# A change to a kernel

A Trainium2 kernel in raw Bass. Each change is traced through the code before it is run; then its result is given, and at the end why.

## The inputs

From the reference program:

~~~python
kernel_name = 'mk_recurrent_d1_jaxref_r8_f9bd36'
~~~

The reference program's inputs, by name, type and shape:

~~~text
L0_attn_x: float32 [1, 2048, 128]
L0_attn_w_qkv: float32 [3072, 128]
L0_attn_w_fproj: float32 [64, 32]
L0_attn_b_fproj: float32 [64]
L0_attn_w_out: float32 [128, 1024]
L0_attn_b_out: float32 [128]
L0_ffn_router_w: float32 [128, 64]
L0_ffn_router_b: float32 [64]
L0_ffn_w1: float32 [64, 128, 32]
L0_ffn_b1: float32 [64, 32]
L0_ffn_w2: float32 [64, 32, 128]
L0_ffn_b2: float32 [64, 128]
L0_ffn_sw1: float32 [2, 128, 256]
L0_ffn_sb1: float32 [2, 256]
L0_ffn_sw2: float32 [2, 256, 128]
L0_ffn_sb2: float32 [2, 128]
~~~

## The kernel

This version passes the check below. Parts that the changes do not touch are left out, as marked.

~~~python
from contextlib import ExitStack
import numpy as np
import concourse.bass as bass
from concourse import mybir
F32 = mybir.dt.float32
F32R = mybir.dt.float32r
F16 = mybir.dt.float16
U32 = mybir.dt.uint32
ALU = mybir.AluOpType
ACT = mybir.ActivationFunctionType
AX = mybir.AxisListType
RMAX = bass.bass_isa.ReduceOp.absmax
P = 128
N = 2048
D = 128
NT = N // P
H = 16
DH = 64
PAIRS = H // 2
QC = 512
NQ = N // QC
QT = QC // P
STEPS = N // (2 * P)
UNITS = 2 * NQ
PAIR_STEPS = UNITS * STEPS
PF = 4
KC = N // 512
LEAD = 3
WCOLS = 5 * DH
E = 64
TOPK = 8
HID = 2560
NB = HID // P
NBR = 2048 // P
EPS = 1e-5
SCALE = DH ** -0.5
VW = 2 * DH + 2
OW = 2 * DH + 1
DMA = 16
MOVES = 18
MAX_AT = 2
PROJ_AT = (0, 3, 7, 9)
ROT_AT = (1, 5, 8, 11)
V_AT = (15, 23)
SPLIT_AT = 24
def dve_low(L):
    return 512 if 2 <= L % (NQ * STEPS) < 17 else 384
# ... lines 48 to 69 left out
PRE = head_items() + max_items(0) + [("turn_max", 0)] + max_items(1)[:2 * (STEPS - MAX_AT)]
A1 = len(PRE) + sum(len(items(0, s, False)) for s in range(STEPS))
AP = sum(len(items(U, s, False)) for U in range(1, UNITS + 1) for s in range(STEPS))
def program(nc, x, w_head, wqkv_all, wf, bf, four, cos, sin, w_out, b_out, rw, rb, w1, b1, w2, b2, sb2,
            expand, eye, out):
    ctx = ExitStack()
    with ctx:
        def sb(name, shape, dt, where=ctx):
            return where.enter_context(nc.sbuf_tensor(name, shape, dt))
        def sem(name):
            return ctx.enter_context(nc.semaphore(name))
        gate = sb("gate", [P, NT, D], F32)
        xh16 = sb("xh16", [P, N], F16)
        xl16 = sb("xl16", [P, N], F16)
        cos_sb = sb("cos_sb", [P, N], F32)
        sin_sb = sb("sin_sb", [P, N], F32)
        fenc = sb("fenc", [P, N], F32)
        eye_sb = sb("eye_sb", [P, P], F32)
        bout_sb = sb("bout_sb", [P, D], F32)
        wmax = sb("wmax", [P, 4], F32)
        early = ExitStack()
        x_sb = sb("x_sb", [P, NT, D], F32, early)
        xn = sb("xn", [P, NT, D], F32, early)
        x_hi = sb("x_hi", [P, N], F32R, early)
        x_lo = sb("x_lo", [P, N], F32R, early)
        stats = sb("stats", [P, NT, 6], F32, early)
        mv = sb("mv", [P, NT, 2], F32, early)
        rs = sb("rs", [P, 4, NT], F32, early)
        wqkv_sb = sb("wqkv_sb", [P, 3 * H * DH], F32, early)
        four_sb = sb("four_sb", [32, N], F32, early)
        wf_sb = sb("wf_sb", [32, P], F32, early)
        bf_sb = sb("bf_sb", [P, 1], F32, early)
        rw_sb = sb("rw_sb", [P, E], F32, early)
        rw_hi = sb("rw_hi", [P, E], F32R, early)
        rw_lo = sb("rw_lo", [P, E], F32R, early)
        rb_sb = sb("rb_sb", [P, E], F32, early)
        logit = sb("logit", [P, NT, E], F32, early)
# ... lines 107 to 110 left out
        cwt = sb("cwt", [P, NT, 2, E], F32, early)
        cw = sb("cw", [P, N], F32R, early)
        ex_in = sb("ex_in", [P, NBR, P], F32, early)
        ex = sb("ex", [P, NBR, P], F32R, early)
        w1_sb = sb("w1_sb", [P, HID], F32, early)
        w1_hi = sb("w1_hi", [P, HID], F32R, early)
        w1_lo = sb("w1_lo", [P, HID], F32R, early)
        b1_sb = sb("b1_sb", [P, NB], F32, early)
        w2_sb = sb("w2_sb", [P, NB, D], F32, early)
        b2_sb = sb("b2_sb", [P, D], F32, early)
        b2_hi = sb("b2_hi", [P, D], F32R, early)
        b2_lo = sb("b2_lo", [P, D], F32R, early)
        sb2_sb = sb("sb2_sb", [P, 2], F32, early)
        sb2_sum = sb("sb2_sum", [P, 1], F32, early)
        act_h = sb("act_h", [P, 2, 512], F32, early)
        hid = sb("hid", [P, 2, 512], F32, early)
        gate_t = sb("gate_t", [P, 512], F32, early)
        early.close()
# ... lines 129 to 153 left out
        ps_s = ctx.enter_context(nc.psum_tensor("ps_s", [P, 2, 2, 512], F32))
        ps_a = ctx.enter_context(nc.psum_tensor("ps_a", [P, 2, 512], F32))
        ps_o = ctx.enter_context(nc.psum_tensor("ps_o", [P, 2, 512], F32))
        ld_again = sem("ld_again")
        ld_x, ld_mlp, ld_pos = sem("ld_x"), sem("ld_mlp"), sem("ld_pos")
        dve_seq = sem("dve_seq")
        var_ready, std_ready = sem("var_ready"), sem("std_ready")
        xn_ready, xt_ready, x_split = sem("xn_ready"), sem("xt_ready"), sem("x_split")
        fenc_ready = sem("fenc_ready")
        wmax_ready, wvall_ready = sem("wmax_ready"), sem("wvall_ready")
        logit_ready, shifted, exps = sem("logit_ready"), sem("shifted"), sem("exps")
        cw_tok, cw_turned, cw_ready = sem("cw_tok"), sem("cw_turned"), sem("cw_ready")
        h_ready, c_ready, sil_ready = sem("h_ready"), sem("c_ready"), sem("sil_ready")
        hid_ready, y_done = sem("hid_ready"), sem("y_done")
        gate_sil, gate_turned, gate_done = sem("gate_sil"), sem("gate_turned"), sem("gate_done")
        w_loaded, w_high, w_split = sem("w_loaded"), sem("w_high"), sem("w_split")
# ... lines 170 to 179 left out
        MLP_LOADS = 13
# ... lines 181 to 184 left out
        def _(sp):
            sp.dma_start(x_sb[:], x[0].rearrange("(t p) d -> p t d", p=P)).then_inc(ld_x, DMA)
            sp.dma_start(eye_sb[:], eye).then_inc(ld_x, DMA)
            for dst, src in ((rw_sb, rw), (rb_sb, rb), (wf_sb, wf), (bf_sb, bf), (four_sb, four),
                             (wqkv_sb, wqkv_all), (w1_sb, w1), (b1_sb, b1), (ex_in, expand), (w2_sb, w2),
                             (b2_sb, b2), (sb2_sb, sb2), (bout_sb, b_out)):
                sp.dma_start(dst[:], src).then_inc(ld_mlp, DMA)
            sp.dma_start(cos_sb[:], cos).then_inc(ld_pos, DMA)
            sp.dma_start(sin_sb[:], sin).then_inc(ld_pos, DMA)
            sp.wait_ge(gate_done, 4)
            sp.dma_start(w_in[:], w_head[0]).then_inc(w_loaded, DMA)
            def move(first, end, a, chunks):
                sp.wait_ge(lo_done, chunks + end)
                c = slice(first * 512, end * 512)
                for dst, src, p0 in ((qm1[a][0:DH, c], qk_hi, 0), (qm1[a][DH:P, c], qk_lo, 0),
                                     (km1[a][0:DH, c], qk_hi, DH), (km1[a][DH:P, c], qk_hi, DH),
                                     (qm2[a][0:DH, c], qk_hi, 0), (km2[a][0:DH, c], qk_lo, DH)):
                    sp.dma_start(dst.bitcast(F32), src[p0:p0 + DH, c].bitcast(F32)).then_inc(moved, DMA)
            def max_row(U, consumed):
                a, qc = (U // NQ) % 2, U % NQ
                sp.wait_ge(aux_free, consumed)
                for part in range(2):
                    sp.dma_start(qm2[a][DH + part:DH + part + 1, qc * QC:(qc + 1) * QC].bitcast(F32)
# ... lines 208 to 244 left out
            sp.wait_ge(pl_dve, PAIRS * PAIR_STEPS)
            sp.wait_ge(pl_pool, PAIRS * PAIR_STEPS)
            sp.dma_start(x_again, x[0].rearrange("(t p) d -> p t d", p=P)).then_inc(ld_again, DMA)
            for c in range(NQ):
                sp.wait_ge(fin, c + 1)
                sp.dma_start(out_v[:, QT * c:QT * c + QT, :], o_sb[:, QT * c:QT * c + QT, :]).then_inc(stored, DMA)
            sp.wait_ge(stored, NQ * DMA)
        @block.tensor
        def _(pe):
            mm = nc.tensor.matmul
            def mm3(dst, s_hi, s_lo, m_hi, m_lo, start=True, stop=True):
                mm(dst, s_hi, m_hi, start=start, stop=False)
                mm(dst, s_lo, m_hi, start=False, stop=False)
                return mm(dst, s_hi, m_lo, start=False, stop=stop)
            pe.wait_ge(ld_x, 2 * DMA)
            for c in range(4):
                pe.wait_ge(xn_ready, c + 1)
                for i in range(4):
                    last = nc.tensor.transpose(ps_s[:, c // 2, c % 2, i * P:(i + 1) * P], xn[:, 4 * c + i, :], eye_sb[:])
                last.then_inc(xt_ready, 1)
            pe.wait_ge(x_split, 4)
            pe.wait_ge(ld_mlp, MLP_LOADS * DMA)
            for c in range(4):
                mm(ps_s[:, c // 2, c % 2, :], wf_sb[:], four_sb[:, c * 512:(c + 1) * 512], start=True, stop=True)\
                    .then_inc(fenc_ready, 1)
            pe.wait_ge(dve_seq, 1)
            for i in range(NT):
                dst = ps_o[:, i // 8, (i % 8) * E:(i % 8 + 1) * E]
# ... lines 273 to 276 left out
            pe.wait_ge(cw_tok, 1)
            for c in range(4):
                if c >= 2:
                    pe.wait_ge(cw_ready, c - 1)
                for i in range(4):
                    last = nc.tensor.transpose(ps_a[:, c % 2, i * P:(i + 1) * P], cwt[:, 4 * c + i, :, :], eye_sb[:])
                last.then_inc(cw_turned, 1)
            pe.wait_ge(cw_ready, 4)
            with pe.Fori(0, 4) as tc:
                tok = bass.ts(tc, 512)
                def down(j):
                    if j < NBR:
                        pe.wait_ge(hid_ready, tc * NBR + (j + 1))
                    else:
                        pe.wait_ge(sil_ready, tc * NB + (j + 1))
                    mm(ps_o[:, 0, :], w2_sb[:, j, :], hid[:, j % 2, :], start=False, stop=(j == NB - 1))\
                        .then_inc(y_done, 1)
                mm(ps_o[:, 0, :], b2_hi[:], cw[:, tok], start=True, stop=False)
                mm(ps_o[:, 0, :], b2_lo[:], cw[:, tok], start=False, stop=False)
                for j in range(NB):
                    if j >= 2:
                        pe.wait_ge(sil_ready, tc * NB + (j - 1))
                    c = slice(j * P, (j + 1) * P)
                    mm3(ps_s[:, j % 2, 0, :], w1_hi[:, c], w1_lo[:, c], x_hi[:, tok], x_lo[:, tok]).then_inc(h_ready, 1)
                    if j < NBR:
                        mm(ps_s[:, j % 2, 1, :], ex[:, j, :], cw[:, tok], start=True, stop=True).then_inc(c_ready, 1)
                    if j >= 1:
                        down(j - 1)
                down(NB - 1)
                pe.wait_ge(gate_sil, tc + 1)
                for i in range(4):
                    last = nc.tensor.transpose(ps_a[:, 0, i * P:(i + 1) * P], gate_t[:, i * P:(i + 1) * P], eye_sb[:])
                last.then_inc(gate_turned, 1)
            pe.wait_ge(gate_done, 4)
            def aux(it, k, g, hn, wo_count, turned):
                kind, bank = it[0], k % 2
                dst = ps_a[:, bank, :]
                if k >= 2:
                    pe.wait_ge(aux_free, k - 1 + AP * g)
                if kind == "max":
                    _, U, qt, kc = it
                    a, qc = (U // NQ) % 2, U % NQ
                    if qc == 0 and qt == 0 and kc == 0:
                        pe.wait_ge(moved, DMA * MOVES * (U // NQ + 1) + 2 * DMA * MOVES * g)
                    q0 = qc * QC + qt * P
                    last = mm(dst, qm1[a][:, q0:q0 + P], km1[a][:, kc * 512:(kc + 1) * 512], start=True, stop=True)
                elif kind == "turn_max":
                    U = it[1]
                    pe.wait_ge(max_ready, U + 1 + UNITS * g)
                    last = mm(ps_a[0:QT, bank, 0:P], max_n[:, U % 2, :], eye_sb[:], start=True, stop=True)
                elif kind in ("proj", "rot"):
                    if it == ("proj", 0):
                        pe.wait_ge(w_split, hn + 1)
                    w = slice(0, P) if kind == "proj" else slice(P, 2 * P)
                    t = slice(it[1] * 512, (it[1] + 1) * 512)
                    last = mm3(dst, w_hi[:, w], w_lo[:, w], xh16[:, t], xl16[:, t])
                elif kind == "v":
                    for i in range(8):
                        t = slice((8 * it[1] + i) * P, (8 * it[1] + i + 1) * P)
                        last = mm3(dst[:, i * DH:(i + 1) * DH], xh16[:, t], xl16[:, t], w_hi[:, 2 * P:], w_lo[:, 2 * P:])
                elif kind == "turn_o":
                    pe.wait_ge(o_ready, NQ + it[1] + 1 + UNITS * g)
                    for i in range(QT):
                        last = nc.tensor.transpose(dst[:, i * P:(i + 1) * P], o_sb[:, QT * it[1] + i, :], eye_sb[:])
                else:
                    pe.wait_ge(aux_free, turned + AP * g)
                    pe.wait_ge(wo_loaded, wo_count)
                    for i in range(QT):
                        last = mm(dst[:, i * P:(i + 1) * P], ot_sb[:, i * P:(i + 1) * P], wo_sb[:], start=True, stop=True)
                last.then_inc(aux_ready, 1)
            def scores(L, i, g):
                U = L // STEPS
# ... lines 349 to 361 left out
            def times_v(L, n, g):
                U = L // STEPS
# ... lines 364 to 385 left out
            def unit(U, g, k, last):
                turned = 0
                for s in range(STEPS):
                    L = U * STEPS + s
# ... lines 390 to 421 left out
        def _(act):
            act.wait_ge(var_ready, 1)
            nc.scalar.activation(rs[:, 1, :], rs[:, 0, :], ACT.Sqrt).then_inc(std_ready, 1)
            act.wait_ge(shifted, 1)
            nc.scalar.activation(prob[:], logit[:], ACT.Exp).then_inc(exps, 1)
            act.wait_ge(cw_ready, 4)
            with act.Fori(0, 4) as tc:
                for j in range(NB):
                    act.wait_ge(h_ready, tc * NB + (j + 1))
                    if j < NBR:
                        if j >= 2:
                            act.wait_ge(hid_ready, tc * NBR + (j - 1))
                        dst = act_h[:, j % 2, :]
                    else:
                        act.wait_ge(y_done, tc * NB + (j - 1))
                        dst = hid[:, j % 2, :]
                    nc.scalar.activation(dst, ps_s[:, j % 2, 0, :], ACT.Silu, bias=b1_sb[:, j:j + 1]).then_inc(sil_ready, 1)
                act.wait_ge(y_done, tc * NB + NB)
                nc.scalar.activation(gate_t[:], ps_o[:, 0, :], ACT.Silu, bias=sb2_sum[:, 0:1]).then_inc(gate_sil, 1)
            act.wait_ge(gate_done, 4)
            def exp_step(L, g):
                act.wait_ge(s_ready, L + 1 + PAIR_STEPS * g)
                if L >= PF:
                    act.wait_ge(pl_dve, L - PF + 1 + PAIR_STEPS * g)
                    act.wait_ge(pl_pool, L - PF + 1 + PAIR_STEPS * g)
                if L >= 4:
                    act.wait_ge(pv_done, L - 3 + PAIR_STEPS * g)
                nc.scalar.activation(pf[:, L % PF, :].rearrange("p (i q) -> p i q", i=2), ps_s[:, L % 2, :, :],
                                     ACT.Exp, scale=SCALE)
                nc.scalar.activation(ph[:, L % 4, :].rearrange("p (i q) -> p i q", i=2), ps_s[:, L % 2, :, :],
                                     ACT.Exp, scale=SCALE).then_inc(probs_ready, 1)
            def high_part(c, hn, first):
                if c == 0 and not first:
                    act.wait_ge(moved, DMA * MOVES * hn)
# ... lines 456 to 462 left out
            def unit(U, g, last):
                for s in range(STEPS):
                    L = U * STEPS + s
# ... lines 466 to 484 left out
        def _(dve):
            V = nc.vector
            seq = [0]
            def link(ins):
                seq[0] += 1
                ins.then_inc(dve_seq, 1)
                dve.wait_ge(dve_seq, seq[0])
            dve.wait_ge(ld_mlp, MLP_LOADS * DMA)
            V.tensor_copy(rw_hi[:], rw_sb[:]).then_inc(w_high, 1)
            dve.wait_ge(w_high, 1)
            link(V.tensor_tensor(rw_lo[:], rw_sb[:], rw_hi[:].bitcast(F32), ALU.subtract))
            dve.wait_ge(ld_x, 2 * DMA)
            for i in range(NT):
                st = V.bn_stats(stats[:, i, :], x_sb[:, i, :])
# ... lines 499 to 501 left out
            link(st)
            V.tensor_scalar(rs[:, 0, :], mv[:, :, 1], EPS, None, ALU.add).then_inc(var_ready, 1)
            dve.wait_ge(std_ready, 1)
            link(V.reciprocal(rs[:, 2, :], rs[:, 1, :]))
# ... lines 506 to 509 left out
            for i in range(NT):
                ins = V.tensor_scalar(xn[:, i, :], x_sb[:, i, :], mv[:, i, 0:1], rs[:, 1, i:i + 1], ALU.subtract, ALU.mult)
                if i % 4 == 3:
                    ins.then_inc(xn_ready, 1)
            for c in range(4):
                dve.wait_ge(xt_ready, c + 1)
                t = slice(c * 512, (c + 1) * 512)
                link(V.tensor_copy(x_hi[:, t], ps_s[:, c // 2, c % 2, :]))
                V.tensor_tensor(x_lo[:, t], ps_s[:, c // 2, c % 2, :], x_hi[:, t].bitcast(F32), ALU.subtract)
                link(V.tensor_copy(xh16[:, t], ps_s[:, c // 2, c % 2, :]))
                V.tensor_tensor(xl16[:, t], ps_s[:, c // 2, c % 2, :], xh16[:, t], ALU.subtract).then_inc(x_split, 1)
            link(V.tensor_copy(w1_hi[:], w1_sb[:]))
            V.tensor_tensor(w1_lo[:], w1_sb[:], w1_hi[:].bitcast(F32), ALU.subtract)
            V.tensor_copy(ex[:], ex_in[:])
            link(V.tensor_copy(b2_hi[:], b2_sb[:]))
            V.tensor_tensor(b2_lo[:], b2_sb[:], b2_hi[:].bitcast(F32), ALU.subtract)
            V.tensor_tensor(sb2_sum[:], sb2_sb[:, 0:1], sb2_sb[:, 1:2], ALU.add)
            for c in range(4):
                dve.wait_ge(fenc_ready, c + 1)
                V.tensor_scalar(fenc[:, c * 512:(c + 1) * 512], ps_s[:, c // 2, c % 2, :], bf_sb[:, 0:1], None, ALU.add)
            V.tensor_reduce(wmax[:, 0:1], wqkv_sb[:], AX.X, ALU.max, apply_absolute_value=True).then_inc(wmax_ready, 1)
            dve.wait_ge(logit_ready, 1)
            for b in range(2):
                ins = V.tensor_tensor(logit[:, 8 * b:8 * b + 8, :], ps_o[:, b, :].rearrange("p (t e) -> p t e", t=8),
# ... lines 534 to 551 left out
            for i in range(2):
                ins = V.tensor_tensor(cwt[:, :, i, :], logit[:], rstat[:, 4, :].unsqueeze(2).to_broadcast([P, NT, E]), ALU.mult)
            ins.then_inc(cw_tok, 1)
            for c in range(4):
                dve.wait_ge(cw_turned, c + 1)
                t = slice(c * 512, (c + 1) * 512)
                link(V.tensor_copy(cw[:, t], ps_a[:, c % 2, :]))
                V.tensor_tensor(cw[E:, t], ps_a[E:, c % 2, :], cw[E:, t].bitcast(F32), ALU.subtract).then_inc(cw_ready, 1)
            with dve.Fori(0, 4) as tc:
                for j in range(NBR):
                    dve.wait_ge(sil_ready, tc * NB + (j + 1))
                    dve.wait_ge(c_ready, tc * NBR + (j + 1))
                    if j >= 2:
                        dve.wait_ge(y_done, tc * NB + (j - 1))
                    V.tensor_tensor(hid[:, j % 2, :], ps_s[:, j % 2, 1, :], act_h[:, j % 2, :], ALU.mult)\
                        .then_inc(hid_ready, 1)
                dve.wait_ge(gate_turned, tc + 1)
                V.tensor_copy(gate[:, bass.ts(tc, 4), :], ps_a[:, 0, :].rearrange("p (t d) -> p t d", t=4))\
                    .then_inc(gate_done, 1)
            dve.wait_ge(gate_done, 4)
            dve.wait_ge(ld_pos, 2 * DMA)
            dve.wait_ge(wvall_ready, 1)
# ... lines 574 to 577 left out
            def split_weights(hn):
                dve.wait_ge(w_loaded, DMA * (hn + 1))
                V.tensor_scalar(w_hi[:], w_in[:], wmax[:, 3:4], None, ALU.mult).then_inc(w_high, 1)
                dve.wait_ge(w_high, hn + 2)
                V.scalar_tensor_tensor(out=w_lo[:], in0=w_in[:], scalar=wmax[:, 3:4], in1=w_hi[:],
                                       op0=ALU.mult, op1=ALU.subtract).then_inc(w_split, 1)
            def combine_max(U, g, k):
                dve.wait_ge(aux_free, k)
                V.tensor_reduce(max_n[:, U % 2, :], max_p[:, U % 2, :, :], AX.X, ALU.max, negate=True).then_inc(max_ready, 1)
            def low_probs(L, g):
                dve.wait_ge(probs_ready, L + 1 + PAIR_STEPS * g)
                c = slice(0, dve_low(L))
                V.tensor_tensor(pl[:, L % 4, c], pf[:, L % PF, c], ph[:, L % 4, c], ALU.subtract).then_inc(pl_dve, 1)
            def aux(it, k, g, hn, first, vpar):
                kind = it[0]
# ... lines 593 to 597 left out
                elif kind == "turn_max":
                    U = it[1]
# ... lines 600 to 631 left out
            def unit(U, g, k, last):
                hd = U // NQ
                hn = hd + 1 + 2 * g
                for s in range(STEPS):
                    L = U * STEPS + s
# ... lines 637 to 671 left out
            for it in (("turn_o", NQ - 1), ("out_proj", NQ - 1)):
                aux(it, k, PAIRS - 1, 0, False, 0)
                k += 1
            dve.wait_ge(ld_again, DMA)
            dve.wait_ge(aux_free, k + AP * (PAIRS - 1))
            for c in range(NQ):
# ... lines 678 to 681 left out
                link(V.tensor_tensor(s_acc[:, t, :], s_acc[:, t, :], gate[:, t, :], ALU.mult))
                V.tensor_tensor(o_sb[:, t, :], s_acc[:, t, :], x_again[:, t, :], ALU.add).then_inc(fin, 1)
        @block.gpsimd
        def _(pool):
            G = nc.gpsimd
            pool.wait_ge(wmax_ready, 1)
            G.partition_all_reduce(wmax[:, 1:2], wmax[:, 0:1], P, RMAX).then_inc(wvall_ready, 1)
            pool.wait_ge(wvall_ready, 1)
            pool.wait_ge(gate_done, 4)
            for a in range(2):
                G.memset(km2[a][DH:DH + 2, :].bitcast(F32), 1.0).then_inc(const_ready, 1)
                pool.wait_ge(const_ready, 2 * a + 1)
                G.memset(v_sb[a][:, :, DH:DH + 1], 1.0).then_inc(const_ready, 1)
                pool.wait_ge(const_ready, 2 * a + 2)
            def rope_add(c, hn, k):
                pool.wait_ge(aux_free, k)
                G.tensor_tensor(turn2[:, c % 2, :], turn2[:, c % 2, :], fenc[:, c * 512:(c + 1) * 512], ALU.add).then_inc(rope_a, 1)
                pool.wait_ge(rope_a, 4 * hn + c + 1)
                G.tensor_tensor(turn1[:, c % 2, :], turn1[:, c % 2, :], turn2[:, c % 2, :], ALU.add).then_inc(rope_sum, 1)
            def low_part(c, hn):
                pool.wait_ge(hi_done, 4 * hn + c + 1)
                G.tensor_tensor(qk_lo[:, c * 512:(c + 1) * 512], turn1[:, c % 2, :],
                                qk_hi[:, c * 512:(c + 1) * 512].bitcast(F32), ALU.subtract).then_inc(lo_done, 1)
# ... lines 705 to 718 left out
            def unit(U, g, k, last):
# ... lines 720 to 723 left out
                for s in range(STEPS):
                    L = U * STEPS + s
# ... lines 726 to 759 left out
def constants():
    freqs = (10000.0 ** (-np.arange(0, DH, 2, dtype=np.float64) / DH)).astype(np.float32)
    pos = np.arange(N, dtype=np.float32)[:, None]
    ang = (pos * freqs).astype(np.float64)
    cos = np.repeat(np.cos(ang), 2, axis=1).T.astype(np.float32)
    sin = np.repeat(np.sin(ang), 2, axis=1).T.astype(np.float32)
    sin[:DH // 2] *= -1
    ff = (pos * np.arange(1, 17, dtype=np.float32)).astype(np.float64)
    four = np.concatenate([np.sin(ff), np.cos(ff)], axis=1).T.astype(np.float32)
    expand = np.zeros((P, NBR, P), np.float32)
    for j in range(NBR):
        for c in range(P):
            expand[4 * j + c // 32, j, c] = expand[E + 4 * j + c // 32, j, c] = 1
    return {"cos": np.concatenate([cos, cos]), "sin": np.concatenate([sin, sin]), "four": four,
            "expand": expand, "eye": np.eye(P, dtype=np.float32)}
def kernel(**inputs):
# ... lines 776 to 783 left out
    w1 = _np.concatenate([i["ffn_w1"].transpose(1, 0, 2).reshape(D, -1), i["ffn_sw1"].transpose(1, 0, 2).reshape(D, -1)], axis=1)
    b1 = _np.concatenate([i["ffn_b1"].reshape(-1), i["ffn_sb1"].reshape(-1)]).reshape(NB, P).T
    w2 = _np.concatenate([i["ffn_w2"].reshape(-1, D), i["ffn_sw2"].reshape(-1, D)]).reshape(NB, P, D).transpose(1, 0, 2)
    wf = i["attn_w_fproj"].T
    bf = i["attn_b_fproj"][:, None]
    c = constants()
    arrays = {
# ... lines 791 to 793 left out
        "b_out": _np.tile(i["attn_b_out"], (P, 1)), "rw": i["ffn_router_w"],
        "rb": _np.tile(i["ffn_router_b"], (P, 1)), "w1": w1, "b1": b1, "w2": w2,
# ... lines 796 to 799 left out
    args = [nc.dram_tensor(k, v.shape, _mybir.dt.from_np(v.dtype), kind="ExternalInput").ap() for k, v in arrays.items()]
    args.append(nc.dram_tensor("out", (1, N, D), _mybir.dt.float32, kind="ExternalOutput").ap())
# ... lines 802 to 805 left out
~~~

## The check

Each version is built for the chip and then run in the instruction-level simulator with its race detector on. The run must end, and the outputs must be finite and agree with the reference within bounds. A version can fail by a data race, a semaphore race, a deadlock, NaN or inf, wrong values, a read of memory that it has not written, or a refusal by the build. The simulator fills memory that was never written with NaN and refuses most reads of bytes that still belong to an earlier tile. The race detector takes semaphore waits and drains, with what follows from them, as order. Queue order serves between TensorE's matmuls and transposes, except in the row-tile case below; on another engine it does not order a compute instruction's write after an earlier compute instruction's read, whatever the distance. It also counts as data races, when nothing orders them, two engines on one PSUM bank and 32-partition quadrant, reads included; two matmuls from different row tiles of one tiling mode into one bank and quadrant; and two Pool instructions in which different Q7 cores both read or both write the same 16 partitions, the cores being counted from each operand's start partition. A wait on an engine's compute instruction covers its earlier compute instructions. Most reads of SBUF or PSUM bytes last written under another tensor's name are refused, padding included.

## Change 1, to the kernel above

~~~diff
--- before.py
+++ after.py
@@ -32,6 +32,9 @@
 HID = 2560
 NB = HID // P
 NBR = 2048 // P
+NBS = NB - NBR
+SHARED = NQ * NBS
+DOWN = 3
 EPS = 1e-5
 SCALE = DH ** -0.5
 VW = 2 * DH + 2
@@ -88,15 +91,11 @@
         bout_sb = sb("bout_sb", [P, D], F32)
         wmax = sb("wmax", [P, 4], F32)
         early = ExitStack()
-        x_sb = sb("x_sb", [P, NT, D], F32, early)
-        xn = sb("xn", [P, NT, D], F32, early)
         x_hi = sb("x_hi", [P, N], F32R, early)
         x_lo = sb("x_lo", [P, N], F32R, early)
         stats = sb("stats", [P, NT, 6], F32, early)
         mv = sb("mv", [P, NT, 2], F32, early)
         rs = sb("rs", [P, 4, NT], F32, early)
-        wqkv_sb = sb("wqkv_sb", [P, 3 * H * DH], F32, early)
-        four_sb = sb("four_sb", [32, N], F32, early)
         wf_sb = sb("wf_sb", [32, P], F32, early)
         bf_sb = sb("bf_sb", [P, 1], F32, early)
         rw_sb = sb("rw_sb", [P, E], F32, early)
@@ -108,23 +107,32 @@
         rest = sb("rest", [P, NT, E], F32, early)
         top = sb("top", [P, NT, TOPK], F32, early)
         rstat = sb("rstat", [P, 5, NT], F32, early)
-        cwt = sb("cwt", [P, NT, 2, E], F32, early)
         cw = sb("cw", [P, N], F32R, early)
-        ex_in = sb("ex_in", [P, NBR, P], F32, early)
         ex = sb("ex", [P, NBR, P], F32R, early)
-        w1_sb = sb("w1_sb", [P, HID], F32, early)
         w1_hi = sb("w1_hi", [P, HID], F32R, early)
         w1_lo = sb("w1_lo", [P, HID], F32R, early)
         b1_sb = sb("b1_sb", [P, NB], F32, early)
-        w2_sb = sb("w2_sb", [P, NB, D], F32, early)
+        w2_hi = sb("w2_hi", [P, HID], F32R, early)
+        w2_lo = sb("w2_lo", [P, HID], F32R, early)
         b2_sb = sb("b2_sb", [P, D], F32, early)
         b2_hi = sb("b2_hi", [P, D], F32R, early)
         b2_lo = sb("b2_lo", [P, D], F32R, early)
         sb2_sb = sb("sb2_sb", [P, 2], F32, early)
         sb2_sum = sb("sb2_sum", [P, 1], F32, early)
-        act_h = sb("act_h", [P, 2, 512], F32, early)
-        hid = sb("hid", [P, 2, 512], F32, early)
+        with ExitStack() as over:
+            ex_in = sb("ex_in", [P, NBR, P], F32, over)
+        hid = sb("hid", [P, 4, 512], F32, early)
         gate_t = sb("gate_t", [P, 512], F32, early)
+        with ExitStack() as over:
+            four_sb = sb("four_sb", [32, N], F32, over)
+        cwt = sb("cwt", [P, NT, 2, E], F32, early)
+        with ExitStack() as over:
+            xn = sb("xn", [P, NT, D], F32, over)
+            w1_sb = sb("w1_sb", [P, HID], F32, over)
+            w2_sb = sb("w2_sb", [P, HID], F32, over)
+        hid_hi = sb("hid_hi", [P, 4, 512], F32R, early)
+        hid_lo = sb("hid_lo", [P, 4, 512], F32R, early)
+        wqkv_sb = sb("wqkv_sb", [P, 3 * H * DH], F32, early)
         early.close()
         qm1 = [sb(f"qm1_{a}", [P, N], F32R) for a in range(2)]
         km1 = [sb(f"km1_{a}", [P, N], F32R) for a in range(2)]
@@ -152,19 +160,28 @@
         ot_sb = sb("ot_sb", [P, QC], F32)
         s_acc = sb("s_acc", [P, NT, D], F32)
         ps_s = ctx.enter_context(nc.psum_tensor("ps_s", [P, 2, 2, 512], F32))
+        with ExitStack() as over:
+            ps_y = over.enter_context(nc.psum_tensor("ps_y", [P, N], F32))
         ps_a = ctx.enter_context(nc.psum_tensor("ps_a", [P, 2, 512], F32))
         ps_o = ctx.enter_context(nc.psum_tensor("ps_o", [P, 2, 512], F32))
         ld_again = sem("ld_again")
-        ld_x, ld_mlp, ld_pos = sem("ld_x"), sem("ld_mlp"), sem("ld_pos")
+        ld_x = [sem(f"ld_x{c}") for c in range(4)]
+        ld_eye, ld_small, ld_w1, ld_w2, ld_ex = sem("ld_eye"), sem("ld_small"), sem("ld_w1"), sem("ld_w2"), sem("ld_ex")
+        ld_pos, ld_wqkv = sem("ld_pos"), sem("ld_wqkv")
         dve_seq = sem("dve_seq")
         var_ready, std_ready = sem("var_ready"), sem("std_ready")
-        xn_ready, xt_ready, x_split = sem("xn_ready"), sem("xt_ready"), sem("x_split")
-        fenc_ready = sem("fenc_ready")
+        xn_ready, xt_ready = sem("xn_ready"), sem("xt_ready")
+        x_high, x_split = sem("x_high"), sem("x_split")
+        rw_high, rw_split, b2_high, b2_split = sem("rw_high"), sem("rw_split"), sem("b2_high"), sem("b2_split")
+        mlp_high, mlp_split = sem("mlp_high"), sem("mlp_split")
+        ex_ready = sem("ex_ready")
+        fenc_ready, fenc_done = sem("fenc_ready"), sem("fenc_done")
         wmax_ready, wvall_ready = sem("wmax_ready"), sem("wvall_ready")
         logit_ready, shifted, exps = sem("logit_ready"), sem("shifted"), sem("exps")
-        cw_tok, cw_turned, cw_ready = sem("cw_tok"), sem("cw_turned"), sem("cw_ready")
+        cw_tok, cw_turned, cw_high, cw_ready = sem("cw_tok"), sem("cw_turned"), sem("cw_high"), sem("cw_ready")
         h_ready, c_ready, sil_ready = sem("h_ready"), sem("c_ready"), sem("sil_ready")
         hid_ready, y_done = sem("hid_ready"), sem("y_done")
+        high_shared, high_routed, low_ready = sem("high_shared"), sem("high_routed"), sem("low_ready")
         gate_sil, gate_turned, gate_done = sem("gate_sil"), sem("gate_turned"), sem("gate_done")
         w_loaded, w_high, w_split = sem("w_loaded"), sem("w_high"), sem("w_split")
         wo_loaded = sem("wo_loaded")
@@ -177,20 +194,26 @@
         pv_done, acc_copied = sem("pv_done"), sem("acc_copied")
         rec_ready, osum_ready, o_ready = sem("rec_ready"), sem("osum_ready"), sem("o_ready")
         const_ready, fin, stored = sem("const_ready"), sem("fin"), sem("stored")
-        MLP_LOADS = 13
+        SMALL = 8
         x_again = pf[:, 0:2, :].rearrange("p a (t d) -> p (a t) d", d=D)
         out_v = out[0].rearrange("(t p) d -> p t d", p=P)
         block = ctx.enter_context(nc.Block())
         @block.sync
         def _(sp):
-            sp.dma_start(x_sb[:], x[0].rearrange("(t p) d -> p t d", p=P)).then_inc(ld_x, DMA)
-            sp.dma_start(eye_sb[:], eye).then_inc(ld_x, DMA)
-            for dst, src in ((rw_sb, rw), (rb_sb, rb), (wf_sb, wf), (bf_sb, bf), (four_sb, four),
-                             (wqkv_sb, wqkv_all), (w1_sb, w1), (b1_sb, b1), (ex_in, expand), (w2_sb, w2),
-                             (b2_sb, b2), (sb2_sb, sb2), (bout_sb, b_out)):
-                sp.dma_start(dst[:], src).then_inc(ld_mlp, DMA)
-            sp.dma_start(cos_sb[:], cos).then_inc(ld_pos, DMA)
-            sp.dma_start(sin_sb[:], sin).then_inc(ld_pos, DMA)
+            x_v = x[0].rearrange("(t p) d -> p t d", p=P)
+            for c in range(4):
+                sp.dma_start(gate[:, 4 * c:4 * c + 4, :], x_v[:, 4 * c:4 * c + 4, :]).then_inc(ld_x[c], DMA)
+            sp.dma_start(eye_sb[:], eye).then_inc(ld_eye, DMA)
+            for dst, src in ((rw_sb, rw), (rb_sb, rb), (wf_sb, wf), (bf_sb, bf), (four_sb, four), (b1_sb, b1),
+                             (b2_sb, b2), (sb2_sb, sb2)):
+                sp.dma_start(dst[:], src).then_inc(ld_small, DMA)
+            sp.dma_start(w1_sb[:], w1).then_inc(ld_w1, DMA)
+            sp.dma_start(w2_sb[:], w2).then_inc(ld_w2, DMA)
+            sp.dma_start(ex_in[:], expand).then_inc(ld_ex, DMA)
+            for dst, src in ((cos_sb, cos), (sin_sb, sin), (bout_sb, b_out)):
+                sp.dma_start(dst[:], src).then_inc(ld_pos, DMA)
+            sp.wait_ge(mlp_split, 2)
+            sp.dma_start(wqkv_sb[:], wqkv_all).then_inc(ld_wqkv, DMA)
             sp.wait_ge(gate_done, 4)
             sp.dma_start(w_in[:], w_head[0]).then_inc(w_loaded, DMA)
             def move(first, end, a, chunks):
@@ -256,57 +279,95 @@
                 mm(dst, s_hi, m_hi, start=start, stop=False)
                 mm(dst, s_lo, m_hi, start=False, stop=False)
                 return mm(dst, s_hi, m_lo, start=False, stop=stop)
-            pe.wait_ge(ld_x, 2 * DMA)
+            pe.wait_ge(ld_eye, DMA)
             for c in range(4):
                 pe.wait_ge(xn_ready, c + 1)
                 for i in range(4):
-                    last = nc.tensor.transpose(ps_s[:, c // 2, c % 2, i * P:(i + 1) * P], xn[:, 4 * c + i, :], eye_sb[:])
+                    last = nc.tensor.transpose(ps_y[:, c * 512 + i * P:c * 512 + (i + 1) * P], xn[:, 4 * c + i, :], eye_sb[:])
                 last.then_inc(xt_ready, 1)
-            pe.wait_ge(x_split, 4)
-            pe.wait_ge(ld_mlp, MLP_LOADS * DMA)
-            for c in range(4):
-                mm(ps_s[:, c // 2, c % 2, :], wf_sb[:], four_sb[:, c * 512:(c + 1) * 512], start=True, stop=True)\
-                    .then_inc(fenc_ready, 1)
-            pe.wait_ge(dve_seq, 1)
+            pe.wait_ge(rw_split, 1)
             for i in range(NT):
-                dst = ps_o[:, i // 8, (i % 8) * E:(i % 8 + 1) * E]
+                if i % 4 == 0:
+                    pe.wait_ge(x_split, i // 4 + 1)
+                dst = ps_s[:, i // 8, 1, (i % 8) * E:(i % 8 + 1) * E]
                 t = slice(i * P, (i + 1) * P)
                 mm3(dst, x_hi[:, t], x_lo[:, t], rw_hi[:], rw_lo[:], stop=False)
                 last = mm(dst, x_lo[:, t], rw_lo[:], start=False, stop=True)
             last.then_inc(logit_ready, 1)
+            pe.wait_ge(ld_small, SMALL * DMA)
+            for c in range(4):
+                mm(ps_y[:, c * 512:(c + 1) * 512], wf_sb[:], four_sb[:, c * 512:(c + 1) * 512], start=True, stop=True)\
+                    .then_inc(fenc_ready, 1)
+            def up(tc, j, n):
+                if not (isinstance(n, int) and n < 2):
+                    pe.wait_ge(sil_ready, n - 1)
+                c = slice(j * P, (j + 1) * P)
+                tok = bass.ts(tc, 512)
+                mm3(ps_s[:, j % 2, 0, :], w1_hi[:, c], w1_lo[:, c], x_hi[:, tok], x_lo[:, tok]).then_inc(h_ready, 1)
+                if j < NBR:
+                    if not (isinstance(n, int) and n < SHARED + 2):
+                        pe.wait_ge(hid_ready, n - (SHARED + 1))
+                    mm(ps_s[:, j % 2, 1, :], ex[:, j, :], cw[:, tok], start=True, stop=True).then_inc(c_ready, 1)
+            def down(tc, j, n):
+                if isinstance(n, int) and n < SHARED and n % NBS == 0:
+                    pe.wait_ge(fenc_done, n // NBS + 1)
+                pe.wait_ge(low_ready, n + 1)
+                c = slice(j * P, (j + 1) * P)
+                mm3(ps_y[:, bass.ts(tc, 512)], w2_hi[:, c], w2_lo[:, c], hid_hi[:, j % 4, :], hid_lo[:, j % 4, :],
+                    start=(j == NBR), stop=(j == NBR - 1)).then_inc(y_done, 1)
+            def down_b2(tc):
+                mm(ps_y[:, bass.ts(tc, 512)], b2_hi[:], cw[:, bass.ts(tc, 512)], start=False, stop=False)
+                mm(ps_y[:, bass.ts(tc, 512)], b2_lo[:], cw[:, bass.ts(tc, 512)], start=False, stop=False)
+            def turn_gate(tc):
+                pe.wait_ge(gate_sil, tc + 1)
+                for i in range(4):
+                    last = mm(ps_y[:, bass.ds(tc * 512 + i * P, P)], gate_t[:, i * P:(i + 1) * P], eye_sb[:], start=True, stop=True)
+                last.then_inc(gate_turned, 1)
+            pe.wait_ge(mlp_split, 2)
+            pe.wait_ge(fenc_done, 4)
+            for i in range(NBS):
+                up(0, NBR + i, i)
+                if i >= DOWN:
+                    down(0, NBR + i - DOWN, i - DOWN)
+            with pe.Fori(0, NQ - 1) as t:
+                for i in range(NBS):
+                    up(t + 1, NBR + i, t * NBS + (NBS + i))
+                    if i < DOWN:
+                        down(t, NB - DOWN + i, t * NBS + (NBS + i - DOWN))
+                    else:
+                        down(t + 1, NBR + i - DOWN, t * NBS + (NBS + i - DOWN))
             pe.wait_ge(cw_tok, 1)
             for c in range(4):
                 if c >= 2:
                     pe.wait_ge(cw_ready, c - 1)
                 for i in range(4):
-                    last = nc.tensor.transpose(ps_a[:, c % 2, i * P:(i + 1) * P], cwt[:, 4 * c + i, :, :], eye_sb[:])
+                    last = nc.tensor.transpose(ps_s[:, c % 2, 1, i * P:(i + 1) * P], cwt[:, 4 * c + i, :, :], eye_sb[:])
                 last.then_inc(cw_turned, 1)
             pe.wait_ge(cw_ready, 4)
-            with pe.Fori(0, 4) as tc:
-                tok = bass.ts(tc, 512)
-                def down(j):
-                    if j < NBR:
-                        pe.wait_ge(hid_ready, tc * NBR + (j + 1))
+            pe.wait_ge(ex_ready, 1)
+            pe.wait_ge(b2_split, 1)
+            for j in range(NBR):
+                up(0, j, SHARED + j)
+                if j < DOWN:
+                    down(NQ - 1, NB - DOWN + j, SHARED - DOWN + j)
+                else:
+                    if j == DOWN:
+                        down_b2(0)
+                    down(0, j - DOWN, SHARED + j - DOWN)
+            with pe.Fori(0, NQ - 1) as t:
+                for j in range(NBR):
+                    up(t + 1, j, t * NBR + (SHARED + NBR + j))
+                    if j < DOWN:
+                        down(t, NBR - DOWN + j, t * NBR + (SHARED + NBR + j - DOWN))
                     else:
-                        pe.wait_ge(sil_ready, tc * NB + (j + 1))
-                    mm(ps_o[:, 0, :], w2_sb[:, j, :], hid[:, j % 2, :], start=False, stop=(j == NB - 1))\
-                        .then_inc(y_done, 1)
-                mm(ps_o[:, 0, :], b2_hi[:], cw[:, tok], start=True, stop=False)
-                mm(ps_o[:, 0, :], b2_lo[:], cw[:, tok], start=False, stop=False)
-                for j in range(NB):
-                    if j >= 2:
-                        pe.wait_ge(sil_ready, tc * NB + (j - 1))
-                    c = slice(j * P, (j + 1) * P)
-                    mm3(ps_s[:, j % 2, 0, :], w1_hi[:, c], w1_lo[:, c], x_hi[:, tok], x_lo[:, tok]).then_inc(h_ready, 1)
-                    if j < NBR:
-                        mm(ps_s[:, j % 2, 1, :], ex[:, j, :], cw[:, tok], start=True, stop=True).then_inc(c_ready, 1)
-                    if j >= 1:
-                        down(j - 1)
-                down(NB - 1)
-                pe.wait_ge(gate_sil, tc + 1)
-                for i in range(4):
-                    last = nc.tensor.transpose(ps_a[:, 0, i * P:(i + 1) * P], gate_t[:, i * P:(i + 1) * P], eye_sb[:])
-                last.then_inc(gate_turned, 1)
+                        if j == DOWN:
+                            down_b2(t + 1)
+                        down(t + 1, j - DOWN, t * NBR + (SHARED + NBR + j - DOWN))
+                    if j == 6:
+                        turn_gate(t)
+            for j in range(NBR - DOWN, NBR):
+                down(NQ - 1, j, SHARED + (NQ - 1) * NBR + j)
+            turn_gate(NQ - 1)
             pe.wait_ge(gate_done, 4)
             def aux(it, k, g, hn, wo_count, turned):
                 kind, bank = it[0], k % 2
@@ -422,22 +483,55 @@
         def _(act):
             act.wait_ge(var_ready, 1)
             nc.scalar.activation(rs[:, 1, :], rs[:, 0, :], ACT.Sqrt).then_inc(std_ready, 1)
+            act.wait_ge(ld_w1, DMA)
+            nc.scalar.activation(w1_hi[:], w1_sb[:], ACT.Copy).then_inc(mlp_high, 1)
+            act.wait_ge(ld_w2, DMA)
+            nc.scalar.activation(w2_hi[:], w2_sb[:], ACT.Copy).then_inc(mlp_high, 1)
+            for c in range(4):
+                act.wait_ge(xt_ready, c + 1)
+                t = slice(c * 512, (c + 1) * 512)
+                nc.scalar.activation(x_hi[:, t], ps_y[:, t], ACT.Copy).then_inc(x_high, 1)
+                nc.scalar.activation(xh16[:, t], ps_y[:, t], ACT.Copy).then_inc(x_high, 1)
+            act.wait_ge(ld_small, SMALL * DMA)
+            for c in range(4):
+                act.wait_ge(fenc_ready, c + 1)
+                nc.scalar.activation(fenc[:, c * 512:(c + 1) * 512], ps_y[:, c * 512:(c + 1) * 512], ACT.Identity,
+                                     bias=bf_sb[:, 0:1]).then_inc(fenc_done, 1)
             act.wait_ge(shifted, 1)
             nc.scalar.activation(prob[:], logit[:], ACT.Exp).then_inc(exps, 1)
-            act.wait_ge(cw_ready, 4)
-            with act.Fori(0, 4) as tc:
-                for j in range(NB):
-                    act.wait_ge(h_ready, tc * NB + (j + 1))
-                    if j < NBR:
-                        if j >= 2:
-                            act.wait_ge(hid_ready, tc * NBR + (j - 1))
-                        dst = act_h[:, j % 2, :]
-                    else:
-                        act.wait_ge(y_done, tc * NB + (j - 1))
-                        dst = hid[:, j % 2, :]
-                    nc.scalar.activation(dst, ps_s[:, j % 2, 0, :], ACT.Silu, bias=b1_sb[:, j:j + 1]).then_inc(sil_ready, 1)
-                act.wait_ge(y_done, tc * NB + NB)
-                nc.scalar.activation(gate_t[:], ps_o[:, 0, :], ACT.Silu, bias=sb2_sum[:, 0:1]).then_inc(gate_sil, 1)
+            def silu(j, n):
+                act.wait_ge(h_ready, n + 1)
+                if not (isinstance(n, int) and n < 4):
+                    act.wait_ge(low_ready, n - 3)
+                nc.scalar.activation(hid[:, j % 4, :], ps_s[:, j % 2, 0, :], ACT.Silu, bias=b1_sb[:, j:j + 1])\
+                    .then_inc(sil_ready, 1)
+            def high_hidden(j, n):
+                act.wait_ge(sil_ready, n + 1)
+                if not (isinstance(n, int) and n < 4):
+                    act.wait_ge(y_done, n - 3)
+                nc.scalar.activation(hid_hi[:, j % 4, :], hid[:, j % 4, :], ACT.Copy).then_inc(high_shared, 1)
+            def silu_gate(tc):
+                act.wait_ge(y_done, tc * NBR + (SHARED + NBR))
+                if not (isinstance(tc, int) and tc == 0):
+                    act.wait_ge(gate_turned, tc)
+                nc.scalar.activation(gate_t[:], ps_y[:, bass.ts(tc, 512)], ACT.Silu, bias=sb2_sum[:, 0:1]).then_inc(gate_sil, 1)
+            act.wait_ge(ex_ready, 1)
+            for i in range(NBS):
+                silu(NBR + i, i)
+                high_hidden(NBR + i, i)
+            with act.Fori(0, NQ - 1) as t:
+                for i in range(NBS):
+                    silu(NBR + i, t * NBS + (NBS + i))
+                    high_hidden(NBR + i, t * NBS + (NBS + i))
+            act.wait_ge(b2_split, 1)
+            for j in range(NBR):
+                silu(j, SHARED + j)
+            with act.Fori(0, NQ - 1) as t:
+                for j in range(NBR):
+                    silu(j, t * NBR + (SHARED + NBR + j))
+                    if j == 4:
+                        silu_gate(t)
+            silu_gate(NQ - 1)
             act.wait_ge(gate_done, 4)
             def exp_step(L, g):
                 act.wait_ge(s_ready, L + 1 + PAIR_STEPS * g)
@@ -489,13 +583,10 @@
                 seq[0] += 1
                 ins.then_inc(dve_seq, 1)
                 dve.wait_ge(dve_seq, seq[0])
-            dve.wait_ge(ld_mlp, MLP_LOADS * DMA)
-            V.tensor_copy(rw_hi[:], rw_sb[:]).then_inc(w_high, 1)
-            dve.wait_ge(w_high, 1)
-            link(V.tensor_tensor(rw_lo[:], rw_sb[:], rw_hi[:].bitcast(F32), ALU.subtract))
-            dve.wait_ge(ld_x, 2 * DMA)
             for i in range(NT):
-                st = V.bn_stats(stats[:, i, :], x_sb[:, i, :])
+                if i % 4 == 0:
+                    dve.wait_ge(ld_x[i // 4], DMA)
+                st = V.bn_stats(stats[:, i, :], gate[:, i, :])
             link(st)
             for i in range(NT):
                 st = V.bn_aggr(mv[:, i, :], stats[:, i, :])
@@ -508,29 +599,27 @@
             link(V.tensor_scalar(rs[:, 3, :], rs[:, 1, :], -0.5, 1.5, ALU.mult, ALU.add))
             link(V.tensor_tensor(rs[:, 1, :], rs[:, 3, :], rs[:, 2, :], ALU.mult))
             for i in range(NT):
-                ins = V.tensor_scalar(xn[:, i, :], x_sb[:, i, :], mv[:, i, 0:1], rs[:, 1, i:i + 1], ALU.subtract, ALU.mult)
+                ins = V.tensor_scalar(xn[:, i, :], gate[:, i, :], mv[:, i, 0:1], rs[:, 1, i:i + 1], ALU.subtract, ALU.mult)
                 if i % 4 == 3:
                     ins.then_inc(xn_ready, 1)
+            dve.wait_ge(ld_small, SMALL * DMA)
+            V.tensor_copy(rw_hi[:], rw_sb[:]).then_inc(rw_high, 1)
+            V.tensor_copy(b2_hi[:], b2_sb[:]).then_inc(b2_high, 1)
+            V.tensor_tensor(sb2_sum[:], sb2_sb[:, 0:1], sb2_sb[:, 1:2], ALU.add)
+            dve.wait_ge(rw_high, 1)
+            V.tensor_tensor(rw_lo[:], rw_sb[:], rw_hi[:].bitcast(F32), ALU.subtract).then_inc(rw_split, 1)
+            dve.wait_ge(b2_high, 1)
+            V.tensor_tensor(b2_lo[:], b2_sb[:], b2_hi[:].bitcast(F32), ALU.subtract).then_inc(b2_split, 1)
             for c in range(4):
-                dve.wait_ge(xt_ready, c + 1)
                 t = slice(c * 512, (c + 1) * 512)
-                link(V.tensor_copy(x_hi[:, t], ps_s[:, c // 2, c % 2, :]))
-                V.tensor_tensor(x_lo[:, t], ps_s[:, c // 2, c % 2, :], x_hi[:, t].bitcast(F32), ALU.subtract)
-                link(V.tensor_copy(xh16[:, t], ps_s[:, c // 2, c % 2, :]))
-                V.tensor_tensor(xl16[:, t], ps_s[:, c // 2, c % 2, :], xh16[:, t], ALU.subtract).then_inc(x_split, 1)
-            link(V.tensor_copy(w1_hi[:], w1_sb[:]))
-            V.tensor_tensor(w1_lo[:], w1_sb[:], w1_hi[:].bitcast(F32), ALU.subtract)
-            V.tensor_copy(ex[:], ex_in[:])
-            link(V.tensor_copy(b2_hi[:], b2_sb[:]))
-            V.tensor_tensor(b2_lo[:], b2_sb[:], b2_hi[:].bitcast(F32), ALU.subtract)
-            V.tensor_tensor(sb2_sum[:], sb2_sb[:, 0:1], sb2_sb[:, 1:2], ALU.add)
-            for c in range(4):
-                dve.wait_ge(fenc_ready, c + 1)
-                V.tensor_scalar(fenc[:, c * 512:(c + 1) * 512], ps_s[:, c // 2, c % 2, :], bf_sb[:, 0:1], None, ALU.add)
-            V.tensor_reduce(wmax[:, 0:1], wqkv_sb[:], AX.X, ALU.max, apply_absolute_value=True).then_inc(wmax_ready, 1)
+                dve.wait_ge(x_high, 2 * c + 2)
+                V.tensor_tensor(x_lo[:, t], ps_y[:, t], x_hi[:, t].bitcast(F32), ALU.subtract)
+                V.tensor_tensor(xl16[:, t], ps_y[:, t], xh16[:, t], ALU.subtract).then_inc(x_split, 1)
+            dve.wait_ge(ld_ex, DMA)
+            V.tensor_copy(ex[:], ex_in[:]).then_inc(ex_ready, 1)
             dve.wait_ge(logit_ready, 1)
             for b in range(2):
-                ins = V.tensor_tensor(logit[:, 8 * b:8 * b + 8, :], ps_o[:, b, :].rearrange("p (t e) -> p t e", t=8),
+                ins = V.tensor_tensor(logit[:, 8 * b:8 * b + 8, :], ps_s[:, b, 1, :].rearrange("p (t e) -> p t e", t=8),
                                       rb_sb[:].unsqueeze(1).to_broadcast([P, 8, E]), ALU.add)
             link(ins)
             link(V.tensor_reduce(rstat[:, 0, :], logit[:], AX.X, ALU.max))
@@ -549,27 +638,40 @@
             V.tensor_tensor(logit[:], prob[:], rest[:], ALU.subtract)
             link(V.tensor_reduce(rstat[:, 3, :], top[:], AX.X, ALU.add))
             link(V.reciprocal(rstat[:, 4, :], rstat[:, 3, :]))
+            dve.wait_ge(fenc_done, 4)
             for i in range(2):
                 ins = V.tensor_tensor(cwt[:, :, i, :], logit[:], rstat[:, 4, :].unsqueeze(2).to_broadcast([P, NT, E]), ALU.mult)
             ins.then_inc(cw_tok, 1)
             for c in range(4):
                 dve.wait_ge(cw_turned, c + 1)
                 t = slice(c * 512, (c + 1) * 512)
-                link(V.tensor_copy(cw[:, t], ps_a[:, c % 2, :]))
-                V.tensor_tensor(cw[E:, t], ps_a[E:, c % 2, :], cw[E:, t].bitcast(F32), ALU.subtract).then_inc(cw_ready, 1)
-            with dve.Fori(0, 4) as tc:
+                V.tensor_copy(cw[:, t], ps_s[:, c % 2, 1, :]).then_inc(cw_high, 1)
+                dve.wait_ge(cw_high, c + 1)
+                V.tensor_tensor(cw[E:, t], ps_s[E:, c % 2, 1, :], cw[E:, t].bitcast(F32), ALU.subtract).then_inc(cw_ready, 1)
+            dve.wait_ge(ld_wqkv, DMA)
+            V.tensor_reduce(wmax[:, 0:1], wqkv_sb[:], AX.X, ALU.max, apply_absolute_value=True).then_inc(wmax_ready, 1)
+            def weigh(j, n):
+                m = n - SHARED
+                dve.wait_ge(sil_ready, n + 1)
+                dve.wait_ge(c_ready, m + 1)
+                V.tensor_tensor(hid[:, j % 4, :], ps_s[:, j % 2, 1, :], hid[:, j % 4, :], ALU.mult).then_inc(hid_ready, 1)
+                dve.wait_ge(hid_ready, m + 1)
+                dve.wait_ge(y_done, n - 3)
+                V.tensor_copy(hid_hi[:, j % 4, :], hid[:, j % 4, :]).then_inc(high_routed, 1)
+            def keep_gate(tc):
+                dve.wait_ge(gate_turned, tc + 1)
+                V.tensor_copy(gate[:, bass.ts(tc, 4), :], ps_y[:, bass.ts(tc, 512)].rearrange("p (t d) -> p t d", t=4))\
+                    .then_inc(gate_done, 1)
+            for j in range(NBR):
+                weigh(j, SHARED + j)
+            with dve.Fori(0, NQ - 1) as t:
                 for j in range(NBR):
-                    dve.wait_ge(sil_ready, tc * NB + (j + 1))
-                    dve.wait_ge(c_ready, tc * NBR + (j + 1))
-                    if j >= 2:
-                        dve.wait_ge(y_done, tc * NB + (j - 1))
-                    V.tensor_tensor(hid[:, j % 2, :], ps_s[:, j % 2, 1, :], act_h[:, j % 2, :], ALU.mult)\
-                        .then_inc(hid_ready, 1)
-                dve.wait_ge(gate_turned, tc + 1)
-                V.tensor_copy(gate[:, bass.ts(tc, 4), :], ps_a[:, 0, :].rearrange("p (t d) -> p t d", t=4))\
-                    .then_inc(gate_done, 1)
+                    weigh(j, t * NBR + (SHARED + NBR + j))
+                    if j == 7:
+                        keep_gate(t)
+            keep_gate(NQ - 1)
             dve.wait_ge(gate_done, 4)
-            dve.wait_ge(ld_pos, 2 * DMA)
+            dve.wait_ge(ld_pos, 3 * DMA)
             dve.wait_ge(wvall_ready, 1)
             link(V.tensor_scalar(wmax[:, 2:3], wmax[:, 1:2], 2.0 ** -100, None, ALU.max))
             link(V.tensor_single_scalar(wmax[:, 2:3].bitcast(U32), wmax[:, 2:3].bitcast(U32), 0x7F800000, ALU.bitwise_and))
@@ -578,7 +680,7 @@
             def split_weights(hn):
                 dve.wait_ge(w_loaded, DMA * (hn + 1))
                 V.tensor_scalar(w_hi[:], w_in[:], wmax[:, 3:4], None, ALU.mult).then_inc(w_high, 1)
-                dve.wait_ge(w_high, hn + 2)
+                dve.wait_ge(w_high, hn + 1)
                 V.scalar_tensor_tensor(out=w_lo[:], in0=w_in[:], scalar=wmax[:, 3:4], in1=w_hi[:],
                                        op0=ALU.mult, op1=ALU.subtract).then_inc(w_split, 1)
             def combine_max(U, g, k):
@@ -684,9 +786,24 @@
         @block.gpsimd
         def _(pool):
             G = nc.gpsimd
+            for i, (lo, w, hi) in enumerate(((w1_lo, w1_sb, w1_hi), (w2_lo, w2_sb, w2_hi))):
+                pool.wait_ge(mlp_high, i + 1)
+                G.tensor_tensor(lo[:], w[:], hi[:].bitcast(F32), ALU.subtract).then_inc(mlp_split, 1)
+            def low_hidden(j):
+                G.tensor_tensor(hid_lo[:, j % 4, :], hid[:, j % 4, :], hid_hi[:, j % 4, :].bitcast(F32), ALU.subtract)\
+                    .then_inc(low_ready, 1)
+            pool.wait_ge(mlp_split, 2)
+            with pool.Fori(0, NQ) as t:
+                for i in range(NBS):
+                    pool.wait_ge(high_shared, t * NBS + (i + 1))
+                    low_hidden(i)
             pool.wait_ge(wmax_ready, 1)
             G.partition_all_reduce(wmax[:, 1:2], wmax[:, 0:1], P, RMAX).then_inc(wvall_ready, 1)
             pool.wait_ge(wvall_ready, 1)
+            with pool.Fori(0, NQ) as t:
+                for j in range(NBR):
+                    pool.wait_ge(high_routed, t * NBR + (j + 1))
+                    low_hidden(j)
             pool.wait_ge(gate_done, 4)
             for a in range(2):
                 G.memset(km2[a][DH:DH + 2, :].bitcast(F32), 1.0).then_inc(const_ready, 1)
@@ -783,7 +900,7 @@
     w_head = _np.concatenate([w[0], w[1], w[0][:, swap], w[1][:, swap], w[2]], axis=1).transpose(0, 2, 1)
     w1 = _np.concatenate([i["ffn_w1"].transpose(1, 0, 2).reshape(D, -1), i["ffn_sw1"].transpose(1, 0, 2).reshape(D, -1)], axis=1)
     b1 = _np.concatenate([i["ffn_b1"].reshape(-1), i["ffn_sb1"].reshape(-1)]).reshape(NB, P).T
-    w2 = _np.concatenate([i["ffn_w2"].reshape(-1, D), i["ffn_sw2"].reshape(-1, D)]).reshape(NB, P, D).transpose(1, 0, 2)
+    w2 = _np.concatenate([i["ffn_w2"].reshape(-1, D), i["ffn_sw2"].reshape(-1, D)]).reshape(NB, P, D).transpose(1, 0, 2).reshape(P, HID)
     wf = i["attn_w_fproj"].T
     bf = i["attn_b_fproj"][:, None]
     c = constants()
~~~

### Trace

1. Hunks in order.
- Constants: NBS = 4, SHARED = 16, DOWN = 3.
- SBUF: `x_sb` and `act_h` go. `hid` grows to 4 slots; `w2_hi`, `w2_lo`, `hid_hi`, `hid_lo` are new. `ex_in`, `four_sb`, `xn`, `w1_sb`, `w2_sb` move to short-lived stacks under other tensors.
- PSUM: `ps_y` [P, 2048] is allocated and released before `ps_a` and `ps_o`. Semaphores are split and added.
- SP: x goes into `gate` in four loads; `wqkv_sb` loads after `mlp_split` 2.
- PE: transposes into `ps_y`, logits in `ps_s[:, b, 1]`, a shared phase, then a routed phase, `turn_gate` as matmuls.
- ACT: casts, fenc, silu, high parts of the shared blocks.
- DVE: low parts of x, `weigh`, `keep_gate`; the `w_high` wait becomes hn + 1.
- Pool: low parts of the weights and of `hid`.
- Host: w2 reshaped to [P, HID].

2. SBUF overlays, in bytes per partition. `ex_in` is 8192 and `hid` 8192, so `gate_t` lies outside. `four_sb` is 8192, `cwt` 8192. `xn` 8192 + `w1_sb` 10240 + `w2_sb` 10240 = 28672; `hid_hi` 8192 + `hid_lo` 8192 + `wqkv_sb` 12288 = 28672. The early region shrinks, so space is no concern.

3. Can a new tenant write before the old one is read?
- `hid` over `ex_in`: `act.wait_ge(ex_ready, 1)` precedes the first silu.
- `cwt` over `four_sb`: `dve.wait_ge(fenc_done, 4)` follows all four PE reads.
- `hid_hi` over `xn`: ACT has waited `xt_ready` 4 for its casts.
- `hid_lo` over `w1_sb`: Pool waits `mlp_split` 2, and ACT's reads come before `mlp_high`.
- `wqkv_sb` over both weights: SP waits `mlp_split` 2.

Each is rewritten under its own name before its reads. The late tensors over the early region start after `gate_done` 4, which follows the last gate turn and all 80 downs.

4. `gate` now holds x. DVE reads it in bn_stats and in the xn step, and overwrites it in `keep_gate`. Queue order would not cover that write. `xn_ready` on i = 15 reaches PE, then ACT through `xt_ready`, then DVE through `x_high` 8, so the reads are ordered. Each x load has its own semaphore and its full 16 is awaited.

5. `ps_y` before the MLP; its chunk c is one bank, 4 + c. PE transposes chunk c; ACT reads it twice, raising `x_high` to 2c + 2; only then does DVE read that bank. Could ACT and DVE meet in one bank? ACT is by then on chunk c + 1, another bank. The Trainium skill's PSUM page makes different banks safe. fenc matmuls come after the logit loop's `x_split` 4. ACT alone reads fenc, and the first down follows `fenc_done` 4. Closed.

6. Logits use banks 1 and 3; shared `up` uses banks 0 and 2. The cw transposes reuse banks 1 and 3 after `cw_tok`, which covers DVE's logit reads. At c = 2, `cw_ready` 1 frees bank 1. The first routed ex matmul comes after `cw_ready` 4.

7. `up` counts. n = 2 waits `sil_ready` 1: silu 0 has left that bank. n = 16 waits 15: silu 14, also even. n = 18 waits `hid_ready` 1, the product of n = 16, which used bank 1. In loop t = 2, j = 15: n = 2·16 + 47 = 79 waits `sil_ready` 78 and `hid_ready` 62, meaning n = 77, same parity. The ends agree.

8. `down` indices. Prologue i = 3: down(0, 16, 0). Shared t = 0, i = 0: down(0, 17, 1); i = 3: down(1, 16, 4). Routed j = 0: down(3, 17, 13); j = 3: down(0, 0, 16). Routed t = 0, j = 0: down(0, 13, 29). Tail: j = 13..15 gives n = 77..79. Every n appears once, in order, and n % 4 equals j % 4.

9. Does a start flag wipe a partial sum? `start=(j == NBR)` fires once per token chunk at j = 16, the first down there. Each chunk has its own bank, so other chunks' bits are untouched. Bias matmuls add with start False; stop is at j = 15. `turn_gate` starts only after `gate_sil`, when that sum has been read; its four starts clear bits, not data.

10. Four-slot reuse. silu n waits `low_ready` n − 3, so Pool is done with `hid` n − 4, and Pool followed the high copy. The high copy waits `y_done` n − 3, so PE has read `hid_hi` n − 4; PE itself followed Pool's read. Pool's `hid_lo` write follows that high copy, so it is covered too. At n = 16 DVE takes over from ACT with `y_done` 13, which is down 12. The in-place product waits `sil_ready` n + 1, and the copy waits `hid_ready` m + 1. Closed.

11. Deadlock, end of the shared phase. PE has issued up 15 and down 12. high copy 15 wants `y_done` 12, met at 13. Pool finishes 16 and waits `wmax_ready`; DVE needs `cw_turned`, which PE gives next, and `ld_wqkv`, which needs only the weight splits. Pool then takes the routed blocks. silu 20 wants `low_ready` 17; weigh 16 needs silu 16, c 1 and `y_done` 13, all available. down 16 follows up 19, and up 19 wants `hid_ready` 2; weigh 17 wants `y_done` 14, given after up 16. No cycle.

12. Gate in the loop. `silu_gate(t)` at j = 4 wants `y_done` 16t + 32, and down 16t + 31 is issued at j = 2. PE turns at j = 6; up 6 needs only silu 4, issued before `silu_gate`. DVE keeps at j = 7; its weigh 7 wants down 3, issued at PE j = 6 before the turn. `gate_t` reuse waits `gate_turned`. At t = 0 that wait is for 0. The last `silu_gate` wants 80, the exact total. Banks differ from those of the running downs.

13. Semaphores: `mlp_high` and `high_shared` come only from ACT, `high_routed` from DVE, `low_ready` from Pool. `ld_small` has eight DMAs and is awaited at 128; `ld_pos` three at 48. `w_high` lost the rw increment, matching hn + 1.

14. Operands. Pool's operands are all SBUF and start at partition 0, and `pool.wait_ge(gate_done, 4)` separates them from the memset at partition 64. ACT writes fp32r and fp16 only to SBUF. `sb2_sum` precedes `b2_split`, which ACT awaits. fenc reaches Pool through `aux_free` from DVE, which waited `fenc_done`. `b1_sb` and `bf_sb` are covered by ACT's `ld_small` wait. On the host, w2 column j·128 + d remains block j, output d.

15. `ps_a` and `ps_o` now lie over `ps_y`. Printed aux writers fill what they name first; the `times_v`, `take_sums` and most `aux` reader lines are left out. Register-offset matmul outputs into `ps_y` stay within one bank.

16. No fault follows from the printed lines. The riskiest access is the high copy and low part over `hid_hi` and `hid_lo` at the ACT to DVE handover, closed by `dve.wait_ge(y_done, n - 3)`. What remains is the hidden `ps_o` readers and the builder's treatment of dynamic PSUM outputs. The forecast is a pass.

Verdict before the run: it passes the check (chance of passing: 83 in 100).

### Result

The version passed the check.

## Why change 1 passed

A near version failed with a data race:

~~~text
PsumBankConflict: PSUM bank conflict (core 0): DVE READ(ps_y) and the earlier Activation READ(ps_y) both use PSUM bank 4, partitions 0-31, and nothing orders them: the earlier instruction is Activation instruction #5 and engine DVE is only synchronized with Activation instructions through #4.
Prior Instruction I-5464 : ACT Activation out=[dt.float16@xh16_set:[[2048, 128], [1, 512]]] in=[dt.float32@ps_y_set:[[2048, 128], [1, 512]], 0, 1, 0] func=ActivationFunctionType.Copy  update:S[x_high]++1
[cut]
~~~

From that version to this one:

~~~diff
--- before.py
+++ after.py
@@ -322,5 +322,5 @@
                 pe.wait_ge(gate_sil, tc + 1)
                 for i in range(4):
-                    last = nc.tensor.transpose(ps_y[:, bass.ds(tc * 512 + i * P, P)], gate_t[:, i * P:(i + 1) * P], eye_sb[:])
+                    last = mm(ps_y[:, bass.ds(tc * 512 + i * P, P)], gate_t[:, i * P:(i + 1) * P], eye_sb[:], start=True, stop=True)
                 last.then_inc(gate_turned, 1)
             pe.wait_ge(mlp_split, 2)
@@ -613,7 +613,6 @@
             for c in range(4):
                 t = slice(c * 512, (c + 1) * 512)
-                dve.wait_ge(x_high, 2 * c + 1)
+                dve.wait_ge(x_high, 2 * c + 2)
                 V.tensor_tensor(x_lo[:, t], ps_y[:, t], x_hi[:, t].bitcast(F32), ALU.subtract)
-                dve.wait_ge(x_high, 2 * c + 2)
                 V.tensor_tensor(xl16[:, t], ps_y[:, t], xh16[:, t], ALU.subtract).then_inc(x_split, 1)
             dve.wait_ge(ld_ex, DMA)
@@ -682,5 +681,5 @@
                 dve.wait_ge(w_loaded, DMA * (hn + 1))
                 V.tensor_scalar(w_hi[:], w_in[:], wmax[:, 3:4], None, ALU.mult).then_inc(w_high, 1)
-                dve.wait_ge(w_high, hn + 2)
+                dve.wait_ge(w_high, hn + 1)
                 V.scalar_tensor_tensor(out=w_lo[:], in0=w_in[:], scalar=wmax[:, 3:4], in1=w_hi[:],
                                        op0=ALU.mult, op1=ALU.subtract).then_inc(w_split, 1)
~~~

The place where the near version broke is the split of x in `ps_y`. ACT now reads each chunk's bank twice, for `x_hi` and `xh16`, each read raising `x_high`; DVE reads the same bank for `x_lo` and `xl16`. `dve.wait_ge(x_high, 2 * c + 2)` stands before both DVE subtractions, so both ACT reads are complete first. Before the change DVE alone did these copies.

The near version waited only for `2 * c + 1` before the `x_lo` subtraction. At c = 0 that covers ACT instruction #4 (Sqrt, `w1_hi`, `w2_hi`, then `x_hi`) but not #5, the copy into `xh16`, which the message prints. Its `2 * c + 2` wait came after the `x_lo` read. The message names the pair as two reads of `ps_y` in bank 4, partitions 0-31, with DVE synchronized only through #4. The value `x_lo` needs was ready, but the bank was not free.

The deciding rule is that two engines may not access one PSUM bank and 32-partition quadrant unordered, reads included. The message states it, and the PSUM skill page agrees: ScalarE reads against VectorE reads raised `PSUM_COLLISION` on trn2. The near version on a chip is not run.

Elsewhere, `ps_y` chunks occupy separate banks, and `dve.wait_ge(y_done, n - 3)` guards reuse of the `hid_hi` slots.

The trace in hindsight. The forecast was right. Step 5 decided it: it asked whether ACT and DVE meet in one bank and closed that with `x_high` at 2c + 2, the wait that the near version placed only after the `x_lo` read.

Step 12 is false in "up 6 needs only silu 4": `up` also waits `hid_ready`. At t = 0, n = 38, that is 21, the product of m = 20 (n = 36, j = 4). `weigh` 4 comes before `keep_gate`, so the conclusion of no deadlock stands.

Step 14's route for `fenc` through `aux_free` rests on left-out increments, and step 15 on left-out readers of `ps_o`. The pass settles step 16's doubt about dynamic PSUM outputs and those readers for the build and the simulator only.

To carry over. When a change makes two engines read one PSUM bank, check that the second engine's wait covers the first engine's last access to that bank, not merely the instruction that produced the needed value.
